# A change to a kernel

A Trainium2 kernel in raw Bass. Each change is traced through the code before it is run; then its result is given, and at the end why.

## The inputs

From the reference program:

~~~python
kernel_name = 'mk_macaron_d1_jaxref_r4_1d1b89'
~~~

The reference program's inputs, by name, type and shape:

~~~text
L0_attn_x: float32 [4, 1024, 256]
L0_attn_Wq: float32 [256, 256]
L0_attn_Wk: float32 [256, 256]
L0_attn_Wv: float32 [256, 256]
L0_attn_Wa: float32 [256, 512]
L0_attn_Wg: float32 [256, 256]
L0_attn_Wo: float32 [256, 256]
L0_attn_ln1_scale: float32 [256]
L0_attn_ln1_bias: float32 [256]
L0_attn_W1: float32 [256, 1024]
L0_attn_b1: float32 [1024]
L0_attn_W2: float32 [1024, 256]
L0_attn_b2: float32 [256]
L0_attn_ln2_scale: float32 [256]
L0_attn_ln2_bias: float32 [256]
L0_ffn_gate_w: float32 [256, 8]
L0_ffn_gate_b: float32 [8]
L0_ffn_w1: float32 [8, 256, 1024]
L0_ffn_b1: float32 [8, 1024]
L0_ffn_w2: float32 [8, 1024, 256]
L0_ffn_b2: float32 [8, 256]
~~~

## The kernel

This version passes the check below. Parts that the changes do not touch are left out, as marked.

~~~python
from contextlib import ExitStack
import concourse.bass as bass
from concourse import mybir
F32 = mybir.dt.float32
F32R = mybir.dt.float32r
BF16 = mybir.dt.bfloat16
I32 = mybir.dt.int32
ALU = mybir.AluOpType
ACT = mybir.ActivationFunctionType
AX = mybir.AxisListType.X
P = 128
BATCH, SEQ, D, F = 4, 1024, 256, 1024
N = BATCH * SEQ
NE, CAP = 8, 160
SLOTS = NE * CAP
KD, KF = D // P, F // P
NT = N // P
BT = 512
JT = BT // P
NB = N // BT
XB = 2
FIRST_FULL, LAST_FULL = 2, 5
RB = 4
ST = SLOTS // P
# ... lines 25 to 31 stand in the diff
GE = 4
NG = NE // GE
GT = GE * CAP // P
GS = GE * CAP
QT = 2
QW = QT * P
RE, IM, KK, VV, GG, QQ = range(6)
NPR = 6
WE = KD * F + KF * D
TWO_PI = 6.2831845
HALF_PI = 1.5707963
TURN = 0.15915494309189535
SIGN = -2147483648
TINY = 1e-30
LN_EPS, LN_EPS_IN = 1e-6, 1e-5
BIG = 8192.0
FIRST_STEPS = (
    (0, "load_z", 0), (0, "z_stats", 0), (1, "load_z", 0), (2, "load_z", 0), (0, "z_norm", 0), (0, "z_turn", 0),
# ... lines 50 to 70 left out
STEPS = (
# ... lines 72 to 75 left out
    (-2, "gelu", 6), (-2, "logits", 0), (-1, "wo", 0), (0, "project", 5), (-2, "split", 6), (-2, "down", 1),
# ... lines 77 to 85 left out
    (-2, "logits", 1), (3, "load_z", 0), (1, "project", 2), (1, "read", 2), (-1, "out_norm", 0), (-1, "up", 4),
)
LAST_STEPS = (
# ... lines 89 to 92 left out
    (-5, "gelu", 6), (-5, "logits", 0), (-4, "wo", 0), (-3, "project", 5), (-5, "split", 6), (-5, "down", 1),
# ... lines 94 to 102 left out
    (-4, "out_stats", 0), (-4, "mix_split", 1), (-5, "logits", 1), (-2, "project", 2), (-2, "read", 2),
# ... lines 104 to 107 left out
    (-3, "gated", 1), (-4, "gelu", 6), (-4, "logits", 0), (-3, "wo", 0), (-2, "project", 5), (-4, "split", 6),
# ... lines 109 to 117 left out
    (-4, "logits", 1), (-1, "project", 2), (-1, "read", 2), (-3, "out_norm", 0), (-3, "up", 4), (-3, "up", 5),
# ... lines 119 to 121 left out
    (-2, "gated", 0), (-1, "read", 4), (-1, "fold", 4), (-2, "gated", 1), (-3, "gelu", 6), (-3, "logits", 0),
# ... lines 123 to 130 left out
    (-1, "turns", 0), (-2, "out_stats", 0), (-2, "mix_split", 1), (-3, "logits", 1), (-2, "out_norm", 0),
    (-1, "busy", 4), (-2, "up", 4), (-2, "up", 5), (-1, "turned_back", 0), (-1, "scan", 0), (-1, "scan", 1), (-2, "gelu", 4),
    (-2, "gelu", 5), (-2, "split", 4), (-1, "rotate", 0), (-2, "next_turn", 0), (-1, "back", 0), (-2, "split", 5),
    (-2, "up", 6), (-2, "up", 7), (-1, "gated", 0), (-1, "gated", 1), (-2, "gelu", 6), (-2, "logits", 0),
    (-1, "busy", 27), (-1, "wo", 0), (-2, "split", 6), (-2, "down", 1), (-2, "gelu", 7), (-2, "split", 7), (-1, "mix_stats", 0),
    (-1, "choose", 0), (-1, "mix_norm", 0), (-1, "mix_turn", 0), (-2, "out_stats", 1), (-1, "wo", 1),
    (-1, "mix_split", 0), (-1, "up", 0), (-1, "up", 1), (-2, "out_norm", 1), (-1, "gelu", 0), (-1, "gelu", 1),
    (-1, "split", 0), (-1, "split", 1), (-1, "up", 2), (-1, "up", 3), (-1, "gelu", 2), (-1, "split", 2),
    (-1, "gelu", 3), (-1, "split", 3), (-1, "count", 0), (-1, "mix_stats", 1), (-1, "place", 0),
    (-2, "next_turn", 1), (-1, "down", 0), (-1, "mix_norm", 1), (-1, "mix_turn", 1), (-1, "out_stats", 0),
    (-1, "mix_split", 1), (-2, "logits", 1), (-1, "out_norm", 0), (-1, "busy", -7), (-1, "up", 4), (-1, "up", 5), (-1, "gelu", 4),
    (-1, "gelu", 5), (-1, "split", 4), (-1, "next_turn", 0), (-1, "split", 5), (-1, "hot", 0), (-1, "up", 6),
    (-1, "up", 7), (-1, "gelu", 6), (-1, "logits", 0), (-1, "split", 6), (-1, "down", 1), (-1, "list_tokens", 0),
    (-1, "busy", -7), (-1, "gelu", 7), (-1, "split", 7), (-1, "rows", 0), (-1, "out_stats", 1),
    (-1, "out_norm", 1), (-1, "next_turn", 1), (-1, "logits", 1),
    (-1, "list_rows", 0),
# ... lines 147 to 154 left out
    def after(self, n=None):
# ... lines 156 to 186 left out
        self.scattered = scattered
def norm_rows(nc, out, x, mean, rstd):
    return nc.vector.tensor_scalar(out, x, mean, rstd, ALU.subtract, ALU.mult)
def macaron_kernel(nc, x, wq, wk, wv, wa, wg, wo, ln1_s, ln1_b, w1, b1, w2, b2, ln2_s, ln2_b,
                   gate_w, gate_b, ew1, eb1, ew2, eb2, out):
    x_mid = nc.dram_tensor("x_mid", [N, D], F32, kind="Internal").ap()
    z_mid = nc.dram_tensor("z_mid", [N, D], F32, kind="Internal").ap()
    xf = x.rearrange("b s d -> (b s) d")
    outf = out.rearrange("b s d -> (b s) d")
    ctx = ExitStack()
    with ctx:
        def sb(name, shape, dt, c=ctx):
            return c.enter_context(nc.sbuf_tensor(name, shape, dt))
        cst = dict(
            ident=sb("ident", [P, P], F32),
            iota_p=sb("iota_p", [P, P, CT], BF16),
            before_m1=sb("before_m1", [P, P], BF16),
            ones=sb("ones", [P, P], F32), ones_h=sb("ones_h", [P, P], BF16),
# ... lines 205 to 211 stand in the diff
            b1t=sb("b1t", [P, NE * KF], F32), b2t=sb("b2t", [P, NE * KD], F32),
            eps_in=sb("eps_in", [P, ST], F32), eps_ln=sb("eps_ln", [P, ST], F32),
            minus_half=sb("minus_half", [P, ST], F32),
            logits=sb("logits", [P, NT, NE], F32),
            ln1s=sb("ln1s", [P, KD], F32), ln1b=sb("ln1b", [P, KD], F32), b1=sb("b1_t", [P, KF], F32),
        )
        w_in_h, w_in_l = sb("w_in_h", [P, KD, NPR * D], F32R), sb("w_in_l", [P, KD, NPR * D], F32R)
        wo_f = sb("wo_f", [P, KD, D], F32)
        w1_h, w1_l = sb("w1_h", [P, KD, F], F32R), sb("w1_l", [P, KD, F], F32R)
        w2_h, w2_l = sb("w2_h", [P, KF, D], F32R), sb("w2_l", [P, KF, D], F32R)
        ring0 = sb("ring0", [P, WE], F32)
        dense = dict(w_in_h=w_in_h, w_in_l=w_in_l, wo_f=wo_f, w1_h=w1_h, w1_l=w1_l,
                     w2_h=w2_h, w2_l=w2_l)
        dense_src = (wa, wk, wv, wg, wq, wo, w1, w2)
        bank = [ctx.enter_context(nc.psum_tensor(f"bank{k}", [P, 512], F32)) for k in range(8)]
        sems, sems_first = ctx.enter_context(Semaphores(nc)), Semaphores(nc)
        block = ctx.enter_context(nc.Block())
        first = expert_half(nc, 0, sems_first, xf, x_mid, xf, (ln1_s, ln1_b, b1), bank, cst, ring0, gate_w, gate_b, ew1,
                            eb1, ew2, eb2, dense, dense_src)
        block.sync(first.sync)
        block.gpsimd(first.gpsimd)
        block.scalar(first.scalar)
        @block.vector
        def _(v):
            for _ in first.vector(v):
                pass
        @block.tensor
        def _(pe):
            for _ in first.tensor(pe):
                pass
        def second():
            return expert_half(nc, 1, sems, outf, outf, None, None, bank, cst, ring0, gate_w, gate_b, ew1, eb1, ew2,
                               eb2, None, None)
        attention(nc, x_mid, z_mid, outf, bank, cst, dense, ring0, ew1, ew2, w1, b2, ln1_b, ln2_s, ln2_b, block, sems,
                  sems_first, first.scattered, second)
def expert_half(nc, turn, sems, src, dst, copy_from, norms, bank, cst, ring0, gate_w, gate_b, ew1, eb1, ew2, eb2,
                     dense, dense_src):
    first = turn == 0
    with ExitStack() as ctx:
        def sb(name, shape, dt):
            return ctx.enter_context(nc.sbuf_tensor(f"{name}_{turn}", shape, dt))
# ... lines 253 to 257 left out
        mask, seen = sb("mask", [P, NT * NE], BF16), sb("seen", [P, NT * NE], BF16)
        top, best, base, pos, late, tile_f, total, prob = [sb(f"r1{k}", [P, NT], F32) for k in range(8)]
# ... lines 260 to 263 left out
        val_gate = sb("val_gate", [P, NT, 3, ST], BF16)
        if not first:
            sb("live", [P, LIVE], F32)
        hot = sb("hot", [P, NT * P], BF16)
        val_tok = sb("val_tok", [P, NT, 2, ST], BF16)
        val_row = xo[:].rearrange("p a d -> p (a d)")[:, 0:NT * 6 * ST // 2].bitcast(BF16).rearrange(
            "p (t v a) -> p t v a", v=6, a=ST)
        part = sb("part", [P, NT, NPART], BF16)
        warm = sb("warm", [P, 2], F32)
        scratch = eot[:].rearrange("p k n -> p (k n)")
        shifted_l, exp_l, top_l, pos_l = [scratch[:, k * NT * NE:(k + 1) * NT * NE] for k in range(4)]
        row_f = sb("row_f", [P, NT], BF16)
        slot_i, tile_i = [sb(f"r1i{k}", [P, NT], I32) for k in range(2)]
        rest = [sb(f"rest{k}", [P, NT, 2], F32) for k in range(2)]
        grest = [sb(f"grest{k}", [P, NT], F32) for k in range(2)]
        hot_a = scratch[:, 4 * NT * NE:4 * NT * NE + NT * ST // 2].bitcast(BF16).rearrange("p (t a) -> p t a", a=ST)
        routes, rows = ROUTES[turn], ROWS[turn]
        def groups(ts):
            return [(t, min(t + CT, ts[1])) for t in range(*ts, CT)]
        route_groups = [g for ts in routes for g in groups(ts)]
        row_groups = [g for ts in rows for g in groups(ts)]
        group_of = {t: g for g in route_groups for t in range(*g)}
        def hot_group(g):
            return hot[:, g[0] * P:g[1] * P].rearrange("p (r t) -> p r t", t=g[1] - g[0])
        def by_tile(t, ts):
            return by_expert(t, ts).rearrange("p e t -> p t e")
        def by_expert(t, ts):
            return t[:, ts[0] * NE:ts[1] * NE].rearrange("p (e t) -> p e t", e=NE)
        tok_bank, row_bank, spare_bank = (bank[2], bank[0], bank[1]) if first else (bank[0], bank[1], bank[2])
        count_bank = [bank[3] if first else bank[0], bank[3]]
        gate = sb("gate", [P, ST], F32)
        mr = sb("mr", [P, ST, 2], F32)
        empty, ids = sb("empty", [P, ST], F32), sb("ids", [P, ST], F32)
        idx_g, idx_s = sb("idx_g", [P, ST], I32), sb("idx_s", [P, ST], I32)
        if first:
            st = sb("st", [P, 2 * JT, 6], F32)
            gate_wide = sb("gate_wide", [P, KD, 2 * NB * NE // 2 - NE], F32)
            lgt = [xg[:].rearrange("p a d -> p (a d)")[:, k * P:(k + 1) * P] for k in range(2)]
            xc = [sb(f"xc{k}", [P, JT, D], F32) for k in range(RB)]
            xc += [ring[GE - 1][:, k * JT * D:(k + 1) * JT * D].rearrange("p (j d) -> p j d", j=JT) for k in range(NB - RB)]
            xt = [hid[:, k].rearrange("p m n -> p (m n)")[:, 0:KD * BT].rearrange("p (k n) -> p k n", k=KD)
                  for k in range(2)]
        made, ones_made, ident_made = sem("made"), sem("ones_made"), sem("ident_made")
        ln1_in = sem("ln1_in")
        wo_in = sem("wo_in")
        gp_in = sem("gp_in")
        x_in = [sem(f"x_in{k}") for k in range(NB)]
        stored = sem("stored")
        w_in = [sem(f"w_in{k}") for k in range(GE)]
        raw_in = [sem(f"raw_in{k}") for k in range(RB)]
# ... lines 314 to 317 left out
        var_ready, rstd_ready = sem("var_ready"), sem("rstd_ready")
        tp_ready, xt_ready, gated, raw_lg, back_ready = (sem("tp_ready"), sem("xt_ready"), sem("gated"), sem("raw_lg"),
                                                         sem("back_ready"))
# ... lines 321 to 336 left out
        def slots(e):
            return slice(e % GE * CAP, (e % GE + 1) * CAP)
        def tiles_done(e):
            return (e + 1) * CAP // P
        def expert_steps():
            for a in TURN_IN[0]:
                yield "turn_in", a
            yield "up", 0
            yield "list_gates", 0
            for e in range(1, NE):
                if e == 1:
                    for a in TURN_IN[1]:
                        yield "turn_in", a
                yield "up", e
                if e == 1:
                    for a in TURN_IN[2]:
                        yield "turn_in", a
                yield "down", e - 1
                if e > 1:
                    for a in range(tiles_done(e - 3) if e > 2 else 0, tiles_done(e - 2)):
                        yield "turn_out", a
            yield "down", NE - 1
            for a in range(tiles_done(NE - 3) + 1, ST):
                yield "turn_out", a
# ... lines 361 to 364 left out
        def raw_pieces():
            hi, lo = dense["w_in_h"], dense["w_in_l"]
            wa, wk, wv, wg, wq, wo, w1, w2 = dense_src
            for half in range(2):
                c = slice(half * D, (half + 1) * D)
                yield wa[:, c].rearrange("(k p) n -> p k n", p=P), hi[:, :, c], lo[:, :, c]
            for at, w in ((KK, wk), (VV, wv), (GG, wg), (QQ, wq)):
                c = slice(at * D, (at + 1) * D)
                yield w.rearrange("(k p) n -> p k n", p=P), hi[:, :, c], lo[:, :, c]
            for part in range(2):
                c = slice(part * F // 2, (part + 1) * F // 2)
                yield w1[:, c].rearrange("(k p) n -> p k n", p=P), dense["w1_h"][:, :, c], dense["w1_l"][:, :, c]
            for part in range(2):
                c = slice(part * KF // 2, (part + 1) * KF // 2)
                yield (w2[part * F // 2:(part + 1) * F // 2, :].rearrange("(k p) n -> p k n", p=P),
                       dense["w2_h"][:, c, :], dense["w2_l"][:, c, :])
        pieces = list(raw_pieces()) if first else []
# ... lines 382 to 390 left out
        def sync_program(sp):
            if first:
                ln1_s, ln1_b, b1 = norms
                for n in range(NB):
# ... lines 395 to 401 left out
            if first:
# ... lines 403 to 405 left out
            for e in range(NE):
# ... lines 407 to 409 left out
                if first and e == GE - 1:
                    sp.wait_ge(tp_ready, NB * KD)
                    sp.wait_ge(var_ready, NB)
                    sp.wait_ge(stored, 16 * NB)
# ... lines 414 to 417 left out
                if first and e == GE - 1:
# ... lines 419 to 422 left out
                if first and e == GE:
                    raw_loads(sp, RB + 2, len(pieces))
        def gpsimd_program(pool):
            own = Chain(pool, gps)
            nc.gpsimd.memset(warm[:], 0.5).then_inc(warm_in, 1)
            if first:
                def put(t, pattern, base=0, rows=0):
                    own.step(nc.gpsimd.iota(t, pattern=pattern, base=base, channel_multiplier=rows,
                                            allow_small_or_imprecise_dtypes=True))
                nc.gpsimd.memset(cst["ones_h"][:], 1.0).then_inc(ones_made, 1)
                own.link(nc.gpsimd.memset(cst["ident"][:], 0.0))
                nc.gpsimd.affine_select(out=cst["ident"][:], in_=cst["ident"][:], compare_op=ALU.not_equal,
# ... lines 435 to 437 left out
                for t in cst["not_first"].values():
# ... lines 439 to 445 left out
                put(cst["tok"][:, :, 0], [[P, NT]])
                put(cst["tok"][:, :, 1], [[0, NT]], rows=1)
# ... lines 448 to 450 left out
                for t in cst["not_first"].values():
                    own.step(nc.gpsimd.memset(t[:, :, 0:1], 0.0))
                own.after()
                nc.gpsimd.memset(warm[:, 0:1], 0.5).then_inc(made, 1)
                put(cst["iota_p"][:], [[1, P], [0, CT]])
                own.after()
                nc.gpsimd.memset(warm[:, 0:1], 0.5).then_inc(made, 1)
                for n in range(NB):
                    rs = cst["mean_rstd"][:, n * JT:(n + 1) * JT, 1]
                    pool.wait_ge(var_ready, n + 1)
                    own.link(nc.gpsimd.tensor_tensor(rs, rs, cst["eps_in"][:, 0:JT], ALU.add))
                    nc.gpsimd.tensor_tensor(rs, rs, cst["minus_half"][:, 0:JT], ALU.pow).then_inc(rstd_ready, 1)
# ... lines 463 to 467 left out
            if first:
                pool.wait_ge(stored, 16 * NB)
# ... lines 470 to 475 left out
                    oob_is_err=False).then_inc(scattered[a % GT], 16)
            for k in range(GT):
                pool.wait_ge(scattered[k], 16 * NG)
        def vector_program(v):
            own = Chain(v, dve)
            V = nc.vector
            def row_stats(n):
                v.wait_ge(x_in[n], 16)
                at = n % 2 * JT
                for t in range(JT):
                    own.step(V.bn_stats(st[:, at + t, :], xc[n][:, t, :]))
                own.after()
                for t in range(JT):
                    ins = V.bn_aggr(cst["mean_rstd"][:, n * JT + t, :], st[:, at + t, :])
                    if t < JT - 1:
                        own.step(ins)
                ins.then_inc(var_ready, 1)
            def small(c, nt):
# ... lines 494 to 505 stand in the diff
                    rs.unsqueeze(3).to_broadcast([P, nb, JT, NE]), ALU.mult))
                own.link(V.tensor_tensor(lg, lg, small("gate_b", nb * JT), ALU.add))
            def choose(b, ts):
                c, nt = slice(*ts), ts[1] - ts[0]
                lg = cst["logits"][:, c, :]
                own.link(V.reduce_max(top[:, c], lg, AX))
                V.tensor_tensor(by_expert(shifted_l, ts), lg.rearrange("p t e -> p e t"), over(top[:, c], nt),
                                ALU.subtract).then_inc(shifted, 1)
                v.wait_ge(shifted, b + 1)
                own.link(V.scalar_tensor_tensor(by_expert(top_l, ts), by_expert(shifted_l, ts), 0.0,
                                                cst["desc"][:].unsqueeze(2).to_broadcast([P, NE, nt]), ALU.is_equal,
                                                ALU.mult))
                own.link(V.reduce_max(best[:, c], by_tile(top_l, ts), AX))
                own.link(V.tensor_tensor(by_expert(mask, ts), by_expert(top_l, ts), over(best[:, c], nt), ALU.is_equal))
                e = slice(ts[0] * NE, ts[1] * NE)
                V.tensor_tensor_scan(seen[:, e], cst["not_first"][nt][:].rearrange("p e t -> p (e t)"), mask[:, e], 0.0, ALU.mult,
                                     ALU.add).then_inc(seen_ready, 1)
                own.step(V.tensor_scalar(base[:, c], best[:, c], -float(CAP), float(NE * CAP), ALU.mult, ALU.add))
            def place(b, ts):
                c, nt = slice(*ts), ts[1] - ts[0]
                v.wait_ge(count_ready, b + 1)
                own.link(V.tensor_tensor(by_expert(pos_l, ts), by_expert(mask, ts), by_expert(count_bank[b], ts), ALU.mult))
                own.link(V.reduce_sum(pos[:, c], by_tile(pos_l, ts), AX))
                own.step(V.tensor_scalar(late[:, c], pos[:, c], float(CAP), BIG, ALU.is_ge, ALU.mult))
                own.link(V.tensor_tensor(slot_i[:, c], pos[:, c], base[:, c], ALU.add))
                own.link(V.tensor_scalar(tile_i[:, c], slot_i[:, c], 7, None, ALU.logical_shift_right))
                own.step(V.tensor_tensor(tile_f[:, c], tile_i[:, c], late[:, c], ALU.add))
                own.link(V.scalar_tensor_tensor(row_f[:, c], tile_i[:, c], -float(P), slot_i[:, c], ALU.mult, ALU.add))
                own.link(V.tensor_tensor(hot_a[:, c, :], cst["tile_no"][:].unsqueeze(1).to_broadcast([P, nt, ST]),
                                         tile_f[:, c].unsqueeze(2).to_broadcast([P, nt, ST]), ALU.is_equal))
                own.step(V.tensor_tensor(val_tok[:, c, :, :], hot_a[:, c, :].unsqueeze(2).to_broadcast([P, nt, 2, ST]),
                                         cst["tok"][:, c, :].unsqueeze(3).to_broadcast([P, nt, 2, ST]), ALU.mult))
            def make_hot(b, ts):
                if first:
                    v.wait_ge(made, 2)
                for g in groups(ts):
                    n = g[1] - g[0]
                    V.tensor_tensor(hot_group(g), cst["iota_p"][:, :, 0:n],
                                    row_f[:, g[0]:g[1]].unsqueeze(1).to_broadcast([P, P, n]),
                                    ALU.is_equal).then_inc(hot_ready, 1)
            def make_rows(ts):
                for g in groups(ts):
                    val_parts(val_row, g, slice(0, 6)).then_inc(row_val, 1)
# ... lines 549 to 558 left out
            def val_parts(out, ts, parts):
                c, n = slice(*ts), parts.stop - parts.start
# ... lines 561 to 563 left out
            def row_split(ts):
                c = slice(*ts)
                pr = part[:, c, 0:6].rearrange("p t (q k) -> p t q k", k=3)
                three_parts([pr[:, :, :, k] for k in range(3)], cst["mean_rstd"][:, c, :], [r[:, c, :] for r in rest])
            def gate_split():
                v.wait_ge(exped, len(routes))
                for ts in routes:
                    own.step(V.reduce_sum(total[:, slice(*ts)], by_tile(exp_l, ts), AX))
                own.after()
                own.link(V.reciprocal(prob[:], total[:]))
                three_parts([part[:, :, 6 + k] for k in range(3)], prob[:], [r[:] for r in grest])
                val_parts(val_gate, (0, NT), slice(6, 9)).then_inc(gate_val, 1)
            if first:
                row_stats(0)
                v.wait_ge(made, 1)
                v.wait_ge(bt_ready, 1)
                own.step(V.tensor_copy(cst["b1t"][:], bank[4][:, 0:NE * KF]))
                V.tensor_copy(cst["b2t"][:], bank[4][:, NE * KF:NE * (KF + KD)]).then_inc(bt_done, 1)
                v.wait_ge(sum_ready, 1)
                zeros = NB // 2 * NE - NE
                own.link(V.scalar_tensor_tensor(cst["gate_c"][:], bank[5][:, 0:NE].unsqueeze(1).to_broadcast([P, KD, NE]),
                                                -1.0 / D, cst["gate_w"][:], ALU.mult, ALU.add))
# ... lines 586 to 592 stand in the diff
                yield
            place(0, routes[0])
# ... lines 595 to 618 stand in the diff
            def gather_norm(a):
                v.wait_ge(xg_in[a], 16)
                if a >= XB:
                    v.wait_ge(gtp_ready, a - XB + 1)
                norm_rows(nc, xn[:, a % XB, :], xg[:, a, :], mr[:, a, 0:1], mr[:, a, 1:2]).then_inc(gxn_ready, 1)
            for a in TURN_IN[0]:
                gather_norm(a)
            gate_split()
            for a in range(TURN_IN[1][0], ST):
                gather_norm(a)
            v.wait_ge(gates_listed, 1)
            own.link(V.reduce_sum(gate[:], bank[5][:, 0:3 * ST].rearrange("p (k a) -> p a k", a=ST), AX))
            own.link(V.tensor_scalar(empty[:], gate[:], 0.0, BIG, ALU.is_equal, ALU.mult))
            own.step(V.tensor_scalar(gate[:], gate[:], 0.5, None, ALU.mult))
            own.after()
            V.tensor_tensor(idx_s[:], ids[:], empty[:], ALU.add).then_inc(idx_s_ready, 1)
            if first:
                v.wait_ge(wo_in, 16)
            if first:
# ... lines 638 to 643 left out
            for a in range(ST):
# ... lines 645 to 647 left out
                V.scalar_tensor_tensor(xo[:, a % GT, :], bank[6 + a % 2][:, 0:D], gate[:, a:a + 1], xg[:, a, :],
                                       ALU.mult, ALU.add).then_inc(xo_ready, 1)
        def scalar_program(act):
            S = nc.scalar
            if first:
                def raw_logits(b):
                    act.wait_ge(gated, b + 1)
                    S.activation(lgt[b], bank[2 + 4 * b][:, 0:P], ACT.Copy).then_inc(raw_lg, 1)
                for n in range(NB):
# ... lines 657 to 659 left out
                    for d in range(KD):
                        act.wait_ge(tp_ready, KD * n + d + 1)
                        S.activation(xt[n % 2][:, d, :], bank[4 * (n % 2) + d][:], ACT.Copy).then_inc(xt_ready, 1)
                    if n == NB // 2:
                        raw_logits(0)
                raw_logits(1)
            for b, ts in enumerate(routes):
                act.wait_ge(shifted, b + 1)
                e = slice(ts[0] * NE, ts[1] * NE)
# ... lines 669 to 671 left out
            def turn_in(a):
                act.wait_ge(gtp_ready, a + 1)
                S.activation(xdt[:, :, a * P:(a + 1) * P],
                             bank[6 + a % 2][:, 0:KD * P].rearrange("p (k n) -> p k n", k=KD),
                             ACT.Copy).then_inc(xdt_ready, 1)
            def up(e):
                for m in range(KF):
                    b = m % 4
                    act.wait_ge(up_ready[b], 2 * e + m // 4 + 1)
                    S.activation(hid[:, e % 2, m, :], bank[b][:, 0:CAP], ACT.Gelu_apprx_tanh,
                                 bias=cst["b1t"][:, e * KF + m:e * KF + m + 1]).then_inc(gelu_done[b], 1)
            def down(e):
                if e >= GE:
                    act.wait_ge(otp_ready, -(-(e - GE + 1) * CAP // P))
                for d in range(KD):
                    act.wait_ge(down_ready, e * KD + d + 1)
                    S.activation(eot[:, d, slots(e)], bank[4 + d][:, 0:CAP], ACT.Identity,
# ... lines 689 to 693 left out
        def tensor_program(pe):
            T = nc.tensor
            ident = cst["ident"]
            if first:
                def row_turn(n):
# ... lines 699 to 701 left out
                    if n == 1:
                        pe.wait_ge(gate_ready, 1)
                    for d in range(KD):
                        for j in range(JT):
                            ins = T.transpose(bank[4 * (n % 2) + d][:, j * P:(j + 1) * P],
                                              xc[n][:, j, d * P:(d + 1) * P], ident[:])
                        ins.then_inc(tp_ready, 1)
                def row_gate(n):
                    b, i = divmod(n, NB // 2)
                    pe.wait_ge(xt_ready, KD * (n + 1))
                    at = (NB // 2 - 1 - i) * NE
                    for k in range(KD):
                        for j in range(JT):
                            rows = slice(j * NB // 2 * NE, (j + 1) * NB // 2 * NE)
                            ins = T.matmul(bank[2 + 4 * b][rows, 0:P], gate_wide[:, k, at:at + NB // 2 * NE],
                                           xt[n % 2][:, k, j * P:(j + 1) * P], start=i == 0 and k == 0,
                                           stop=i == NB // 2 - 1 and k == KD - 1)
                    if i == NB // 2 - 1:
                        ins.then_inc(gated, 1)
                def row_back(b):
                    pe.wait_ge(raw_lg, b + 1)
                    T.transpose(bank[7][:, b * P:(b + 1) * P], lgt[b], ident[:]).then_inc(back_ready, 1)
            def count(b, ts):
                pe.wait_ge(seen_ready, b + 1)
                nt = ts[1] - ts[0]
                out = count_bank[b][:, ts[0] * NE:ts[1] * NE]
                T.matmul(out, cst["before_m1"][:], mask[:, ts[0] * NE:ts[1] * NE], start=True, stop=False)
                for e in routes[:b]:
                    T.matmul(out, cst["ones_h"][:], by_tile(seen, e)[:, e[1] - e[0] - 1, :].unsqueeze(2).to_broadcast(
                        [P, NE, nt]), start=False, stop=False)
                T.matmul(out, cst["ones_h"][:], seen[:, ts[0] * NE:ts[1] * NE], start=False,
                         stop=True).then_inc(count_ready, 1)
            def keep_busy(n):
                for _ in range(n):
                    T.matmul(spare_bank[:], cst["ones_h"][:],
                             cst["iota_p"][:, 0:BT // CT, :].rearrange("p a b -> p (a b)"), start=True, stop=True)
            def hot_of(t):
                return hot_group(group_of[t])[:, :, t - group_of[t][0]]
            def listed(ts, out, val, parts, ready, done):
                for t in range(*ts):
                    for k, g in enumerate(parts):
                        if t == g[0]:
                            pe.wait_ge(ready, k + 1)
                    ins = T.matmul(out, hot_of(t), val(t), start=t == 0, stop=t == NT - 1)
                if ts[1] == NT:
                    ins.then_inc(done, 1)
            def list_tokens(ts):
                listed(ts, tok_bank[:, 0:2 * ST], lambda t: val_tok[:, t, :, :].rearrange("p v a -> p (v a)"),
                       route_groups, hot_ready, list_ready)
            def list_rows(ts):
                listed(ts, row_bank[:, 0:6 * ST], lambda t: val_row[:, t, :, :].rearrange("p v a -> p (v a)"),
                       row_groups, row_val, rows_listed)
            def list_gates():
                pe.wait_ge(gate_val, 1)
                for t in range(NT):
                    ins = T.matmul(bank[5][:, 0:3 * ST], hot_of(t),
                                   val_gate[:, t, :, :].rearrange("p v a -> p (v a)"), start=t == 0, stop=t == NT - 1)
                ins.then_inc(gates_listed, 1)
            if first:
                pe.wait_ge(ones_made, 1)
                for _ in range(36):
                    T.matmul(bank[3][:, 0:P], cst["ones_h"][:], cst["ones_h"][:], start=True, stop=True)
                pe.wait_ge(ident_made, 1)
                row_turn(0)
                pe.wait_ge(made, 1)
                pe.wait_ge(gp_in, 64)
                T.transpose(bank[4][:, 0:NE * KF], cst["eb"][:], ident[0:NE * KF, 0:NE * KF])
                T.transpose(bank[4][:, NE * KF:NE * (KF + KD)], cst["eb2r"][:],
                            ident[0:NE * KD, 0:NE * KD]).then_inc(bt_ready, 1)
                for k in range(KD):
                    ins = T.matmul(bank[5][:, 0:NE], cst["ones"][:], cst["gate_w"][:, k, :], start=k == 0, stop=k == KD - 1)
                ins.then_inc(sum_ready, 1)
                pe.wait_ge(bt_done, 1)
                for n in range(1, NB):
                    row_turn(n)
# ... lines 777 to 793 stand in the diff
                list_tokens(routes[0])
                yield
                list_rows(rows[0])
                yield
                keep_busy(1)
                count(1, routes[1])
                keep_busy(10)
                list_tokens(routes[1])
                keep_busy(4)
                list_rows(rows[1])
            keep_busy(5)
            def turn_in(a):
                pe.wait_ge(gxn_ready, a + 1)
                if a >= 2:
                    pe.wait_ge(xdt_ready, a - 1)
                if a == 0:
                    pe.wait_ge(rows_listed, 1)
                for d in range(KD):
                    ins = T.transpose(bank[6 + a % 2][:, d * P:(d + 1) * P], xn[:, a % XB, d * P:(d + 1) * P],
                                      ident[:])
                ins.then_inc(gtp_ready, 1)
            def up(e):
# ... lines 816 to 818 left out
                for m in range(KF):
# ... lines 820 to 822 left out
                    for k in range(KD):
                        ins = T.matmul(bank[b][:, 0:CAP], w1_of(s)[:, k, m * P:(m + 1) * P],
                                       xdt[:, k, e * CAP:(e + 1) * CAP], start=k == 0, stop=k == KD - 1)
                    ins.then_inc(up_ready[b], 1)
            def down(e):
# ... lines 828 to 833 left out
                for d in range(KD):
                    for m in range(KF):
                        ins = T.matmul(bank[4 + d][:, 0:CAP], w2_of(e % GE)[:, m, d * P:(d + 1) * P],
# ... lines 837 to 840 left out
            def turn_out(a):
# ... lines 842 to 846 left out
                c = slice(a % GT * P, (a % GT + 1) * P)
                for d in range(KD):
                    ins = T.transpose(bank[6 + a % 2][:, d * P:(d + 1) * P], eot[:, d, c], ident[:])
# ... lines 850 to 854 left out
def attention(nc, x_mid, z_mid, outf, bank, cst, dense, ring0, ew1, ew2, w1, b2, ln1_b, ln2_s, ln2_b, block, sems,
              sems_first, scattered, second):
    with ExitStack() as ctx:
        def sb(name, shape, dt=F32):
            return ctx.enter_context(nc.sbuf_tensor(name, shape, dt))
# ... lines 860 to 863 left out
        ident = cst["ident"]
# ... lines 865 to 894 left out
        proj = bank[0:2]
        upb = bank[2:4]
        turn_n, turn_x, o_attn, o_ffn = bank[4:8]
# ... lines 898 to 927 left out
        def tiles(b, q):
            return slice(b.n * JT + q * QT, b.n * JT + (q + 1) * QT)
        def is_first(b):
            return isinstance(b.i, int) and b.c == 0
        def run(eng, do, own, per):
# ... lines 933 to 941 left out
            for k, name, j in LAST_STEPS:
                if name in do:
                    at = Block(0, NB + k)
                    do[name](at, j)
        @block.gpsimd
        def _(pool):
# ... lines 948 to 957 left out
            def power(rs, mv, eps, n, done, shift=None):
                own.step(G.tensor_tensor(rs[:], mv[:, :, 1], cst[eps][:, 0:n], ALU.add))
# ... lines 960 to 962 left out
                ins = G.tensor_tensor(rs[:], rs[:], cst["minus_half"][:, 0:n], ALU.pow)
                if shift is not None:
                    own.link(ins)
                    ins = G.tensor_tensor(shift[:], shift[:], rs[:], ALU.mult)
# ... lines 967 to 970 left out
            def z_norm(b, j):
                rows = z_mid[bass.ds(b.n * BT, BT), :].rearrange("(j p) d -> p j d", p=P)
                pool.wait_ge(z_ready, JT * (b.n + 1))
                pool.dma_start(rows, zb[b.par][:]).then_inc(z_stored[b.par], 16)
# ... lines 975 to 988 left out
            def out_norm(b, q):
                rows = outf[bass.ds(b.n * BT + q * QW, QW), :].rearrange("(j p) d -> p j d", p=P)
                pool.wait_ge(x_ready, 2 * b.n + (q + 1))
                pool.dma_start(rows, xo[:]).then_inc(o_stored, 16)
                pool.wait_ge(var[2], 2 * b.n + (q + 1))
                power(cst["mean_rstd"][:, tiles(b, q), 1], cst["mean_rstd"][:, tiles(b, q), :], "eps_in", QT, rstd[2])
            run(pool, dict(z_stats=z_stats, z_norm=z_norm, mix_stats=mix_stats, mix_norm=mix_norm,
                           out_stats=out_stats, out_norm=out_norm), own, 2 * (3 + 2 * (3 + 1 + 3)))
            pool.wait_ge(o_stored, 16 * 2 * NB)
            for k in range(2):
                pool.wait_ge(z_stored[k], 16 * NB // 2)
# ... lines 1000 to 1003 left out
        def _(sp):
            def load_z(b, j):
                rows = x_mid[bass.ds(b.n * BT, BT), :].rearrange("(j p) d -> p j d", p=P)
# ... lines 1007 to 1015 left out
                else:
                    sp.dma_start(zb[b.par][:], rows).then_inc(z_in[b.par], 16)
# ... lines 1018 to 1034 left out
            sp.wait_ge(yg_done, 2 * NB)
            last.sync(sp)
        @block.vector
        def _(v):
# ... lines 1039 to 1070 left out
            def z_low(b, j):
                if is_first(b):
# ... lines 1073 to 1075 left out
                    own.step(V.tensor_copy(ident_r[:], ident[:]))
# ... lines 1077 to 1118 left out
            def phase(b, j):
                for h in range(KD):
                    first = 0.0 if b.par == 0 else carry[:, h, 0:1]
                    v.wait_ge(angle, b.n * 2 + (h + 1))
                    V.tensor_tensor_scan(td[:, h, :], tb[:, h, :], tb[:, h, :], first, ALU.add,
# ... lines 1124 to 1143 left out
            def scan(b, part):
# ... lines 1145 to 1147 left out
                for h in hs:
                    first = 0.0 if b.par == 0 else carry[:, h, 1 + part:2 + part]
                    own.step(V.tensor_tensor_scan(out[:, h, :], tg[:, h, :], src[:, h, :], first, ALU.mult, ALU.add))
# ... lines 1151 to 1187 left out
            def split(b, j):
                q, m = divmod(j, KF // 2)
                v.wait_ge(gelu_done[m % 2], b.n * 4 + (2 * q + m // 2 + 1))
                pair = slice(2 * m, 2 * m + 2)
# ... lines 1192 to 1207 left out
            def out_norm(b, q):
# ... lines 1209 to 1220 left out
                stats(lambda t: xo[:, t, :], stq[2], cst["mean_rstd"][:, tiles(b, q), :], QT, var[2])
            def logits(b, q):
# ... lines 1223 to 1225 left out
                for t in range(QT):
                    no = b.n * JT + q * QT + t
                    ins = V.scalar_tensor_tensor(cst["logits"][:, no, :], turn_x[:, t * NE:(t + 1) * NE],
                                                 cst["mean_rstd"][:, no, 1:2], cst["gate_b"][:], ALU.mult, ALU.add)
# ... lines 1230 to 1233 left out
            def choose(b, j):
                v.wait_ge(lgq_done, 2 * (NB - 1) - (1 if EARLY < (NB - 1) * JT else 0))
                next(half)
# ... lines 1237 to 1240 left out
            run(v, dict(choose=choose, place=half_step, hot=half_step, rows=half_step, z_stats=z_stats, z_norm=z_norm, z_low=z_low, fold=fold, size=size,
                        denominator=denominator, tangent=tangent, phase=phase, turns=whole, gate=gate,
                        turned_back=turned_back, scan=scan, rotate=rotate, gated=gated, mix_stats=mix_stats, mix_split=mix_split,
                        split=split, out_stats=out_stats, out_norm=out_norm, logits=logits),
                own, 2 * (per_block + 2 * per_quarter) + 3)
            v.wait_ge(lgq_done, 2 * NB)
# ... lines 1247 to 1249 left out
        def _(act):
# ... lines 1251 to 1253 left out
            def norm_rows_act(out, x, rs, shift, n, done, each=False):
                for t in range(n):
                    ins = S.activation(out[:, t, :], x[:, t, :], ACT.Identity, scale=rs[:, t:t + 1],
# ... lines 1257 to 1361 left out
        def _(pe):
            T = nc.tensor
            def split_matmul(out, left, right, start, stop):
                T.matmul(out, left[0], right[0], start=start, stop=False)
                T.matmul(out, left[0], right[1], start=False, stop=False)
                return T.matmul(out, left[1], right[0], start=False, stop=stop)
            def keep_busy(n, to):
                for _ in range(n):
                    T.matmul(to[:], cst["ones_h"][:], cst["iota_p"][:, 0:BT // CT, :].rearrange("p a b -> p (a b)"),
                             start=True, stop=True)
            keep_busy(30, upb[0])
            pe.wait_ge(par_ready, 1)
            def z_turn(b, j):
                if is_first(b):
                    pe.wait_ge(z_tile[0], 16)
                    keep_busy(16, upb[0])
                    for k in range(KD):
                        for t in range(JT):
                            if k == 0:
                                pe.wait_ge(z_ready, t + 1)
                            ins = T.transpose(proj[k][:, t * P:(t + 1) * P], zb[0][:, t, k * P:(k + 1) * P], ident[:])
# ... lines 1383 to 1386 left out
                for t in range(JT):
                    pe.wait_ge(z_ready, JT * b.n + t + 1)
                    for k in range(KD):
                        ins = T.transpose(proj[k][:, t * P:(t + 1) * P], zb[b.par][:, t, k * P:(k + 1) * P], ident[:])
                        if t == JT - 1:
                            ins.then_inc(proj_ready[k], 1)
            def busy(b, n):
                if b.n < NB // 2:
                    keep_busy(n, upb[0])
                elif n < 0:
                    pe.wait_ge(proj_read[1], NB * 7)
                    keep_busy(-n, proj[1])
                else:
                    pe.wait_ge(proj_read[0], NB * 7)
                    keep_busy(n, proj[0])
            def project(b, j):
                h, i = divmod(j, 3)
                for n in range(2):
                    wait(pe, proj_read[n], b.n * 7 + (1 + 3 * h + i))
                    c = slice((2 * i + n) * D + h * P, (2 * i + n) * D + (h + 1) * P)
# ... lines 1407 to 1412 left out
            def hidden_bias():
                pe.wait_ge(w1_in, 16)
                for m in range(KF):
                    for k in range(KD):
                        ins = T.matmul(o_ffn[:, m:m + 1], w1_raw[:, k, m * P:(m + 1) * P], cst["ln1b"][:, k:k + 1],
                                       start=k == 0, stop=k == KD - 1)
                ins.then_inc(b1_ready, 1)
            def wo(b, q):
                quarter_no = b.n * 2 + q
                if is_first(b) and q == 0:
                    hidden_bias()
                    keep_busy(18, o_attn)
                pe.wait_ge(yg_done, b.n * 2 + 2)
                wait(pe, o_attn_read, quarter_no)
                for t in range(QT):
                    c = slice((q * QT + t) * P, (q * QT + t + 1) * P)
                    for k in range(KD):
                        ins = T.matmul(o_attn[:, t * D:(t + 1) * D], yo[:, k, c], wo_f[:, k, :], start=k == 0,
                                       stop=k == KD - 1)
                ins.then_inc(wo_ready, 1)
            def mix_turn(b, q):
# ... lines 1434 to 1436 left out
                for k in range(KD):
                    for t in range(QT):
                        ins = T.transpose(turn_n[:, k * QW + t * P:k * QW + (t + 1) * P], vn[:, t, k * P:(k + 1) * P],
                                          ident[:])
                ins.then_inc(nt_ready, 1)
            def up(b, j):
# ... lines 1443 to 1446 left out
                for t in range(2):
                    c = slice((2 * m + t) * P, (2 * m + t + 1) * P)
# ... lines 1449 to 1452 left out
            def down(b, q):
# ... lines 1454 to 1457 left out
                for t in range(QT):
                    c = slice(t * P, (t + 1) * P)
# ... lines 1460 to 1464 left out
[:, m, c], ht_l[:, m, c]), (w2_h[:, m, :], w2_l[:, m, :]), m == 0, False)
                    T.matmul(o, ones_r[:], b2_hl[:], start=False, stop=False)
                    for k in range(KD):
                        part = o[:, k * P:(k + 1) * P]
                        T.matmul(part, yt_h[q][:, k, c], ident_r[:], start=False, stop=False)
                        ins = T.matmul(part, yt_l[:, k, c], ident_r[:], start=False, stop=k == KD - 1)
                ins.then_inc(down_ready, 1)
            def next_turn(b, q):
# ... lines 1473 to 1475 left out
                for k in range(KD):
                    for t in range(QT):
                        ins = T.transpose(turn_x[:, k * QW + t * P:k * QW + (t + 1) * P], xo[:, t, k * P:(k + 1) * P],
                                          ident[:])
                ins.then_inc(x3t_ready, 1)
            def logits(b, q):
                pe.wait_ge(x3t_done, b.n * 2 + (q + 1))
                for t in range(QT):
                    for k in range(KD):
                        ins = T.matmul(turn_x[:, t * NE:(t + 1) * NE], x3t[:, k, t * P:(t + 1) * P],
# ... lines 1486 to 1490 left out
            run(pe, dict(z_turn=z_turn, busy=busy, project=project, wo=wo, mix_turn=mix_turn, up=up, down=down,
                         next_turn=next_turn, logits=logits, count=half_step, list_tokens=half_step,
                         list_rows=half_step), Chain(pe, actc), 0)
# ... lines 1494 to 1513 left out
~~~

## The check

Each version is built for the chip and then run in the instruction-level simulator with its race detector on. The run must end, and the outputs must be finite and agree with the reference within bounds. A version can fail by a data race, a semaphore race, a deadlock, NaN or inf, wrong values, a read of memory that it has not written, or a refusal by the build. The simulator fills memory that was never written with NaN and refuses most reads of bytes that still belong to an earlier tile. The race detector takes semaphore waits and drains, with what follows from them, as order. Queue order serves between TensorE's matmuls and transposes, except in the row-tile case below; on another engine it does not order a compute instruction's write after an earlier compute instruction's read, whatever the distance. It also counts as data races, when nothing orders them, two engines on one PSUM bank and 32-partition quadrant, reads included; two matmuls from different row tiles of one tiling mode into one bank and quadrant; and two Pool instructions in which different Q7 cores both read or both write the same 16 partitions, the cores being counted from each operand's start partition. A wait on an engine's compute instruction covers its earlier compute instructions. Most reads of SBUF or PSUM bytes last written under another tensor's name are refused, padding included.

## Change 1, to the kernel above

~~~diff
--- before.py
+++ after.py
@@ -25,7 +25,7 @@
 TURN_IN = (range(0, 2), range(2, 5), range(5, ST))
 EARLY = NT - 6
 LIVE = 4576
-ROUTES = (((0, NT // 2), (NT // 2, NT)), ((0, EARLY), (EARLY, NT)))
+ROUTES = (((0, NT),), ((0, EARLY), (EARLY, NT)))
 ROWS = ROUTES
 NPART = 9
 CT = NT // 2
@@ -205,7 +205,7 @@
             desc=sb("desc", [P, NE], F32),
             tile_no=sb("tile_no", [P, ST], F32),
             tok=sb("tok", [P, NT, 2], BF16),
-            not_first={n: sb(f"not_first{n}", [P, NE, n], F32) for n in (NT // 2, EARLY, NT - EARLY)},
+            not_first={n: sb(f"not_first{n}", [P, NE, n], F32) for n in (NT, EARLY, NT - EARLY)},
             mean_rstd=sb("mean_rstd", [P, NT, 2], F32), gate_c=sb("gate_c", [P, KD, NE], F32),
             gate_w=sb("gate_w_sb", [P, KD, NE], F32), gate_b=sb("gate_b_sb", [P, NE], F32),
             eb=sb("eb", [NE * KF, P], F32), eb2r=sb("eb2r", [NE * KD, P], F32),
@@ -494,12 +494,13 @@
                 return cst[c][:].unsqueeze(1).to_broadcast([P, nt, NE])
             def over(t, nt):
                 return t.unsqueeze(1).to_broadcast([P, NE, nt])
-            def row_logits(b, ts):
-                nb = len(range(*ts)) // JT
-                v.wait_ge(rstd_ready, ts[1] // JT)
+            def row_logits(b):
+                nb = NB // 2
+                c = slice(b * nb * JT, (b + 1) * nb * JT)
+                v.wait_ge(rstd_ready, (b + 1) * nb)
                 v.wait_ge(back_ready, b + 1)
-                lg = cst["logits"][:, slice(*ts), :]
-                rs = cst["mean_rstd"][:, slice(*ts), 1].rearrange("p (n j) -> p n j", j=JT)
+                lg = cst["logits"][:, c, :]
+                rs = cst["mean_rstd"][:, c, 1].rearrange("p (n j) -> p n j", j=JT)
                 own.link(V.tensor_tensor(
                     lg.rearrange("p (n j) e -> p n j e", j=JT),
                     bank[7][:, b * P:(b + 1) * P].rearrange("p (j n e) -> p n j e", j=JT, e=NE),
@@ -586,7 +587,8 @@
                 V.tensor_copy(gate_wide[:, :, zeros:zeros + NE], cst["gate_c"][:]).then_inc(gate_ready, 1)
                 for n in range(1, NB):
                     row_stats(n)
-                row_logits(0, routes[0])
+                row_logits(0)
+                row_logits(1)
                 choose(0, routes[0])
             else:
                 choose(0, routes[0])
@@ -595,24 +597,16 @@
             yield
             make_hot(0, routes[0])
             yield
-            if routes[0] in rows:
-                row_split(routes[0])
+            row_split(routes[0])
+            if not first:
                 make_rows(routes[0])
-            yield
-            if first:
-                row_logits(1, routes[1])
-            choose(1, routes[1])
-            place(1, routes[1])
-            make_hot(1, routes[1])
-            if routes[1] in rows:
+                yield
+                choose(1, routes[1])
+                place(1, routes[1])
+                make_hot(1, routes[1])
                 row_split(routes[1])
-            for ts in rows:
-                if ts not in routes:
-                    row_split(ts)
             list_ids()
-            for ts in rows:
-                if ts not in routes[:-1]:
-                    make_rows(ts)
+            make_rows(routes[-1])
             v.wait_ge(rows_listed, 1)
             own.link(V.reduce_sum(mr[:], row_bank[:, 0:6 * ST].rearrange("p (q k a) -> p a q k", k=3, a=ST),
                                   AX))
@@ -777,17 +771,15 @@
                     if n == NB // 2 + 1:
                         row_back(0)
                     row_gate(n - 1)
-                    if n == NB - 2:
-                        count(0, routes[0])
                 row_gate(NB - 1)
                 row_back(1)
+                pe.wait_ge(made, 2)
+                keep_busy(14)
+                count(0, routes[0])
+                keep_busy(18)
                 list_tokens(routes[0])
+                keep_busy(10)
                 list_rows(rows[0])
-                count(1, routes[1])
-                keep_busy(14)
-                list_tokens(routes[1])
-                keep_busy(10)
-                list_rows(rows[1])
             else:
                 count(0, routes[0])
                 yield
~~~

### Trace

1. Hunks in order.
 - `ROUTES[0]` becomes `((0, NT),)`: one 32-tile route for the first turn. `ROWS` follows it.
 - `not_first` gets keys 32, 26 and 6 instead of 16, 26 and 6, in SBUF.
 - `row_logits(b)` computes its own tile range. It touches bank[7], `logits`, `mean_rstd`, `rstd_ready` and `back_ready`.
 - The vector program runs `row_logits(0)` and `row_logits(1)` before `choose(0, routes[0])`.
 - The later vector section is regrouped: `row_split`, `make_rows`, the yields and `list_ids`.
 - The tensor program loses `count(0, routes[0])` at `n == NB - 2` and loses `count(1, ...)`. It gains `pe.wait_ge(made, 2)`, `keep_busy(14)`, `count(0)` and `keep_busy(18)` after `row_back(1)`.

2. Route shapes. NT = 32 and CT = 16, so `groups((0, 32))` gives (0,16) and (16,32). These are the same hot groups as before, so `hot_group` and `group_of` do not change, and `iota_p[:, :, 0:n]` still has n = 16. `choose` with nt = 32 looks up `not_first[32]`, which exists. The second turn uses 26 and 6, which also exist. The Pool code fills them with `for t in cst["not_first"].values()`, so key 32 is written before `made`. The dict grows from 48·8·4 = 1536 to 64·8·4 = 2048 bytes, which is 512 bytes more per partition. The total cannot be formed from the printed lines, and the growth is small.

3. Does any per-route semaphore count now come up short? `shifted` rises once, and the scalar loop `for b, ts in enumerate(routes)` runs once. `gate_split` waits `exped` for `len(routes)` = 1; the line that raises `exped` is left out, but it lies in that per-route loop. `seen_ready` reaches 1 and `count(0)` waits for 1. `count_ready` reaches 1 and `place(0)` waits for 1. `hot_ready` reaches 2 for the two groups, as does `row_val`. `listed` waits k+1 at t = 0 and t = 16. The counts agree.

4. `count(0)` for the whole range: `out = bank[3][:, 0:256]`, 256 fp32 columns, inside one 512-column bank. `for e in routes[:0]` is empty, so the group is start on `before_m1` with the mask, then stop on `ones_h` with `seen`. `place` reads the same 256 columns as (e t) with t = 32. Layout and operands agree.

5. Can the new order deadlock? The vector program waits `rstd_ready` 8, which follows `var_ready` 8 after `row_stats(7)`, and `back_ready` 2, which comes from `row_back(1)`. PE issues that before `count(0)`, the point where it waits for the vector program. After that, `list_tokens` waits `hot_ready`, `list_ids` needs the token list, `make_rows` follows, and `list_rows` waits `row_val`. That is a chain with no cycle.

6. `keep_busy(14)` writes `spare_bank`, bank[1], and reads `iota_p`. `pe.wait_ge(made, 2)` covers the `iota_p` write. Bank[1] was last filled by `row_turn(6)` and read by the scalar engine. `row_gate(6)` waited `xt_ready` KD·7 = 14, which covers d = 0 and 1 of n = 6. Nothing printed touches bank[1] beside it at that point.

7. The removed `count(0, routes[0])` carried `pe.wait_ge(seen_ready, b + 1)`. What else did that wait order? In the old program the vector sequence was `row_logits(0)`, then `choose(0)`, whose scan raises `seen_ready`. PE waited for it at n = 6, so everything PE issued later, `row_back(1)` included, came after the vector read in `row_logits(0)`. With the count moved behind `row_back(1)`, that edge is gone. What else could order the two?

8. The two accesses are these.
 - Read: `bank[7][:, b * P:(b + 1) * P]` in `row_logits(0)`, columns 0 to 127 of bank 7, all 128 partitions, VectorE. It is issued after `rstd_ready` ≥ 4 and `back_ready` ≥ 1.
 - Write: `T.transpose(bank[7][:, b * P:(b + 1) * P], lgt[b], ident[:])` with b = 1, columns 128 to 255 of the same bank, all partitions, TensorE.
 
 The columns are disjoint, but bank and quadrants are equal. The Trainium skill's page on PSUM says a collision goes by bank and quadrant, disjoint columns included.

9. Do the waits order them? Before `row_back(1)`, PE waits `raw_lg` ≥ 2. The scalar engine raises that after `act.wait_ge(gated, 2)`, and `gated` 2 comes from PE's own `row_gate(7)`. That in turn waits `xt_ready` 16, from scalar copies of the `row_turn(7)` output. The first three lines of `row_turn` are left out, but its printed vector wait is `gate_ready`, raised before `row_stats(1)`. On the printed vector path, `row_logits(0)` comes after `row_stats(7)`, and nothing between it and `choose` raises a semaphore. `row_logits` itself uses only `own.link`; the next printed increments are `shifted` and `seen_ready`, both after `row_logits(1)`. That call needs `back_ready` 2, so it already lies behind the write. A PE wait on either ahead of `row_back(1)` would be a cycle.

10. In the other direction, `row_logits(0)` waits only `back_ready` ≥ 1, which `row_back(0)` meets at n = 5, and `rstd_ready` ≥ 4. Neither shows that `row_back(1)` has finished. The read and the write are therefore unordered both ways. `row_logits(1)` is safe for its own columns through `back_ready` 2, but that wait stands after the read in `row_logits(0)`.

11. Remaining places. In the second turn, yields and calls come in the former sequence: `row_split`, `make_rows`, yield, `choose(1)`, `place`, `make_hot`, `row_split`, `list_ids`, `make_rows(routes[-1])`. The generator stepping stays aligned. `place(0)` reads bank[3] while PE runs `keep_busy(18)` in bank[1], so they use different banks. `list_tokens` goes to bank[2], whose scalar read closed through `raw_lg`.

12. Weighing. One fault was found: TensorE's `row_back(1)` write into bank 7 and VectorE's `row_logits(0)` read of bank 7 share all four quadrants, and no wait chain orders them. The lost order came from the removed early `count(0)`. A detector that goes by wait order should flag it whatever the timing. Values, counts and shapes otherwise look sound, so the forecast is a data race on PSUM.

Verdict before the run: it fails with a data race (chance of passing: 5 in 100).

### Result

The version failed with a data race.

~~~text
PsumBankConflict: PSUM bank conflict (core 0): PE WRITE(bank7) and the earlier DVE READ(bank7) both use PSUM bank 7, partitions 0-31, and nothing orders them: the earlier instruction is DVE instruction #69 and engine PE is only synchronized with DVE instructions through #12.
Prior Instruction I-585 : DVE TensorTensor wait:S[back_ready_0]>=1 out=[dt.float32@logits_set:[[256, 128], [1, 128]]] in=[dt.float32@bank7_set:[[512, 128], [8, 4], [32, 4], [1, 8]], dt.float32@mean_rstd_set+1:[[64, 128], [2, 16], [0, 8]]] op=AluOpType.mult  update:S[dve_0]++1
Current Instruction I-965 :  PE Matmult wait:S[raw_lg_0]>=2 out=[dt.float32@bank7_set+128:[[512, 128], [1, 128]]] in=[dt.float32@ident_set:[[128, 128], [1, 128]], dt.float32@xg_0_set+128:[[2560, 128], [1, 128]]] start_tensor_calc=True stop_tensor_calc=True is_transpose=True tile_size=(128, 128) tile_position=(0, 0)  update:S[back_ready_0]++1
~~~

## Trying a fix

Steps 7 to 10 found this fault: DVE #69 waits only `back_ready_0` >= 1, and PE, synchronized through #12, writes `bank7_set+128`. The read must wait for both transposes; a PE wait on a later vector increment would form a cycle, as step 9 shows.

~~~diff
--- before.py
+++ after.py
@@ -499,5 +499,5 @@
                 c = slice(b * nb * JT, (b + 1) * nb * JT)
                 v.wait_ge(rstd_ready, (b + 1) * nb)
-                v.wait_ge(back_ready, b + 1)
+                v.wait_ge(back_ready, 2)
                 lg = cst["logits"][:, c, :]
                 rs = cst["mean_rstd"][:, c, 1].rearrange("p (n j) -> p n j", j=JT)
~~~

Both transposes raise `back_ready`, so `row_logits(0)` now reads bank 7 after both writes. Count 2 is reachable: `row_back(1)` depends on scalar copies and `gate_ready`, raised before `row_stats(1)`, not on `row_logits(0)`. The later bank 7 writes of `turn_in` follow `gxn_ready`. No space is added. A second fault behind this one, in left-out lines or the regrouped route work, is the remaining risk, and it looks modest. Chance of passing: 88 in 100.

The patched version passed the check.

The run confirms that no race remains in the simulator; the patched version was not run on a chip. The patch cures the fault and gives up the overlap of `row_logits(0)` with the wait for `row_back(1)`. "a PE wait on a later vector increment would form a cycle" is too wide: step 9 shows it for `shifted` and `seen_ready`. A PE wait on the `dve_0` increment of the read itself would form none, so `row_back` is another place to mend.

## Why change 1 failed

The rule that decides the case is bank and 32-partition quadrant, disjoint columns included; it comes from the check and the Trainium skill's PSUM page. Before the change, `count(0, routes[0])` at `n == NB - 2` waited `seen_ready` ahead of `row_back(1)`, and `choose(0)` raises it after `row_logits(0)`. By that page a chip is harmed too when the two overlap: `PSUM_COLLISION` and mostly wrong data for the reader.

The trace in hindsight. The forecast was right for the right cause: steps 7, 8 and 10 hold and decide the case.

Step 9 is false in "nothing between it and `choose` raises a semaphore": the read in `row_logits(0)` itself carries `update:S[dve_0]++1`. The conclusion stands, since the message shows that PE had waited only for much earlier vector work.

Recounted and right: 1536 and 2048 bytes, 256 count columns, `xt_ready` 14 and 16, `row_back(0)` at n = 5, `gated` 2 from `row_gate(7)`.

Step 3 on `exped`, step 5 on `list_ids`, and step 9 on `row_turn` rested partly on left-out lines. The message settles the doubt in step 9. The patched version ran to its end with right values, which agrees with steps 3, 5 and 11.

To carry over. When a semaphore wait is moved later in an engine's program, list the PSUM accesses it used to precede, and check by bank and quadrant, not by columns, that each is still ordered against the reads and writes of the other engines.
